# A change to a kernel

A Trainium2 kernel in raw Bass. Each change is traced through the code before it is run; then its result is given, and at the end why.

## The inputs

The reference program's inputs, by name, type and shape:

~~~text
x: float32 [64, 32, 512]
ctx_768: float32 [64, 257, 384]
L0_xattn_Wq: float32 [512, 1024]
L0_xattn_Wk: float32 [384, 1024]
L0_xattn_Wv: float32 [384, 1024]
L0_xattn_Wo: float32 [1024, 512]
L0_xattn_bo: float32 [512]
L0_attn_Wq: float32 [512, 1024]
L0_attn_Wk: float32 [512, 1024]
L0_attn_Wv: float32 [512, 1024]
L0_attn_Wo: float32 [1024, 512]
L0_attn_rel_bias_emb: float32 [32, 16]
L0_ffn_clip_x: float32 [1]
L0_ffn_clip_down: float32 [1]
L0_ffn_w_gate: float32 [1408, 512]
L0_ffn_w_up: float32 [1408, 512]
L0_ffn_w_down: float32 [512, 1408]
~~~

## The kernel

This version passes the check below. Parts that the changes do not touch are left out, as marked.

~~~python
from contextlib import ExitStack
import concourse.bass as bass
import numpy as np
from concourse import mybir
ALU = mybir.AluOpType
ACT = mybir.ActivationFunctionType
F32 = mybir.dt.float32
F32R = mybir.dt.float32r
BF16 = mybir.dt.bfloat16
I32 = mybir.dt.int32
AX_X = mybir.AxisListType.X
P = 128
EPS = 1e-5
# ... lines 14 to 86 left out
def self_units(group_chunks):
# ... lines 88 to 90 left out
    for s in range(4):
        for j in range(8):
            if j:
                u.append((("Q", s, j), ("q0", "q1")[j % 2]))
            if j:
                u += [(("SC", s, j - 1, par), ("s0", "s1")[par]) for par in range(2)]
            u.append((("K", s, j), ("o0", "o1")[j % 2]))
            if j in CHUNK_AT and CHUNK_AT.index(j) < group_chunks[s]:
                u += [(("GUT", chunk), "t1")] if chunk < 11 else [(("DT", chunk - 11, 0), "t1"), (("DT", chunk - 11, 1), "t0")]
                chunk += 1
        u.append((("V2", s, 0, 0), "q0"))
        u += [(("SC", s, 7, par), ("s0", "s1")[par]) for par in range(2)]
        u += [(("V2", s, 0, 1), "q1"), (("V2", s, 1, 0), "q0"), (("V2", s, 1, 1), "q1")]
        for i in range(4):
            u += [(("A2", s, i, b), ("s0", "s1", "o0", "o1")[b]) for b in range(4)]
            if i == 0:
                u.append((("V2", s, 2, 0), "q0"))
            if i == 1:
# ... lines 109 to 120 stand in the diff
    return [(("XQ", 0), "q0"), (("XQ", 1), "q1")]
def gate_up_units(last=False):
    u = [((w, i), (("s0", "s1", "t0"), ("o0", "o1", "t1"))[w == "U"][i % 3]) for i in range(11) for w in "GU"]
    return u + (x_units() if not last else [])
def down_units():
    u = []
    for n in range(4):
        u += [(("DN", n, m), (("q0", "q1", "t0", "t1"), ("s0", "s1", "o0", "o1"))[n % 2][m]) for m in range(4)]
    u.append((("DN", 3, 4), "q0"))
# ... lines 130 to 136 left out
def build_kernel(nc, x, ctx_768, Wq, Wk, Wv, Wo, bo, a_Wq, a_Wk, a_Wv, a_Wo, rel_emb, clip_x, clip_down,
                 w_gate, w_up, w_down, out):
    NB, SQ, D = x.shape
    SK, DC = ctx_768.shape[1:]
    INNER = Wq.shape[1]
    HEADS, DH = 16, 64
    assert INNER == HEADS * DH and SQ == 32 and SK == 2 * P + 1
    TOK = NB * SQ
    TILES = TOK // P
    KD, KC, KI = D // P, DC // P, INNER // P
# ... lines 147 to 156 left out
    x1_dram = out_rows
    ctx = ExitStack()
    with ctx:
        def sem(name):
            return ctx.enter_context(nc.semaphore(name))
# ... lines 162 to 170 left out
        zero, minus_half = constants[:, 0:1], constants[:, 4:8]
# ... lines 172 to 175 left out
        X_BUFS = sb.where["x_two"]
        x_out4 = nc.alloc_sbuf_tensor_at("x_out4", [P, 4, D], F32, offset=X_BUFS)
        group_stats = sb("group_stats", [P, 4, 6], F32)
        group_ln = sb("group_ln", [P, 6, 4], F32)
        tiny = sb("tiny", [P, 16], F32)
        clips = sb("clips", [P, 2], F32)
        xmax = sb("xmax", [P, TILES], F32)
        PHASES = sb.at
        GROUP = 4
        GROUPS = TILES // GROUP
# ... lines 186 to 238 left out
        w2_raw, w2_low, w2_high = {}, {}, {}
# ... lines 240 to 257 left out
        w_stage = nc.alloc_sbuf_tensor_at("w_stage", [P, 2, D], F32, offset=spare.at)
        wd_stage = spare("wd_stage", [P, HID], F32)
        w_nat = nc.alloc_sbuf_tensor_at("w_nat", [P, 2, D], BF16, offset=spare.at)
        wd_nat = spare("wd_nat", [P, HID], BF16)
        w_turned = spare("w_turned", [P, FC, P], BF16)
        aT2 = sb("aT2", [P, 2, KI, P], F32R)
        assert spare.at <= sb.at
        bias = sb("bias", [P, HEADS, SQ], F32)
        x_res2 = sb("x_res2", [P, D], F32)
        assert sb.at == CT0_AT
        xnT2 = sb("xnT2", [P, 2, KD, GROUP, P], F32R)
        mx2 = sb("mx2", [P, GROUP, HEADS], F32)
        sum2 = sb("sum2", [P, HEADS], F32)
        wrow = sb("wrow", [P, 8], F32)
        out_stats = sb("out_stats", [P, GROUP, 6], F32)
        out_ln = sb("out_ln", [P, 6, GROUP], F32)
# ... lines 274 to 279 stand in the diff
        wd_dram = nc.dram_tensor("down_turned", [KD, P, HID], BF16, kind="Internal").ap()
        wgu_dram = nc.dram_tensor("gate_up_turned", [FC, P, 2 * KD * P], BF16, kind="Internal").ap()
        x2_all = nc.alloc_sbuf_tensor_at("x2_all", [P, TILES, D], F32, offset=PHASES)
        sb = Places(nc, PHASES)
        xn3_all = sb("xn3_all", [P, TILES, D], F32)
# ... lines 285 to 289 left out
        row = sb("row", [P, D], F32)
# ... lines 291 to 295 left out
        x_stage = spare("x_stage", [P, 4, D], F32)
# ... lines 297 to 312 left out
        s_xres = sem("x_res_loaded")
# ... lines 314 to 331 left out
        s_x3 = sem("x_normed_for_ffn")
# ... lines 333 to 368 left out
        s_rden = sem("inverse_sum_ready")
        s_scaled = sem("probs_scaled_by_act")
        s_normed = sem("probs_scaled_by_dve")
        s_ln2 = sem("output_norm_step")
        s_wgu = sem("gate_up_chunk_stored")
# ... lines 374 to 379 stand in the diff
            out = {b: 0 for b in BANKS}
            for units, times in lists:
                for b, n in numbered(units)[1].items():
                    out[b] += n * times
            return out
        class Stage:
            def __init__(self, start, sections):
                self.sections, self.end = {}, dict(start)
                for name, units, t0, turns in sections:
                    places, per = numbered(units)[0], total((units, 1))
                    at = {b: self.end[b] - per[b] * t0 for b in BANKS}
# ... lines 391 to 590 left out
        def pe_cross_tile(pe, t, section):
            begun, more = section != "first", section != "last"
# ... lines 593 to 633 left out
        def act_high(act, place, out, in_):
            ps, _ = full(act, place)
            nc.scalar.activation(out, in_(ps), ACT.Copy).then_inc(copied[place[0]], 1)
# ... lines 637 to 648 left out
        def act_group_qk(act, s, j):
            wait_slot(act, s, j)
            for c in range(KC):
                ps, free = full(act, project(("QK", s, j, c, 0)))
                nc.scalar.activation(staged[:, j % 4, :, 0, c * P:(c + 1) * P], tokens_of(ps), ACT.Copy).then_inc(free, 1)
# ... lines 654 to 657 left out
        def act_start_weights(act, r):
# ... lines 659 to 661 left out
            if r:
                ps, free = full(act, project(("RT",)))
                nc.scalar.activation(flat(rem_all[:]), ps[:, 0:KC * NB], ACT.Copy).then_inc(free, 1)
        def act_qk_high(act, t, rg):
            act.wait_ge(s_qraw, 16 * t + 16)
            nc.scalar.activation(qk[:, 0, rg, :, :, :].rearrange("p c b (h q) -> p h (c b) q", h=4),
                                 raw[:, :, rg, :].rearrange("p h (a q) -> p h a q", q=SQ), ACT.Copy).then_inc(s_qhi, 1)
# ... lines 669 to 718 left out
        def act_cross_tile(act, t, section):
            begun, more = section != "first", section != "last"
# ... lines 721 to 786 left out
        def dve_low(dve, place, split, out, high, in_):
            bk, _ = place
            dve.wait_ge(copied[bk], split[1] + 1)
            nc.vector.tensor_tensor(out, in_(bank[bk]), high.bitcast(F32), ALU.subtract).then_inc(drained[bk], 1)
        def project_low(dve, unit, out, high, in_):
            dve_low(dve, project(unit), SPLIT1(unit, 0, "project"), out, high, in_)
        class Chain:
            def __init__(self, dve, done, counter=s_dve):
                self.dve, self.done, self.n, self.counter = dve, done, 0, counter
            def step(self, ins):
                ins.then_inc(self.counter, 1)
                self.n += 1
            def link(self, ins):
                self.step(ins)
                self.dve.wait_ge(self.counter, self.done + self.n)
# ... lines 802 to 816 left out
        def pool_first_self_norm(pool):
            G = nc.gpsimd
            mean, var = (first_self[:, 0:2 * GROUP].rearrange("p (t a) -> p t a", a=2)[:, :, k] for k in range(2))
            wide, root = (first_self[:, k * GROUP:(k + 1) * GROUP] for k in (2, 3))
            pool.wait_ge(s_lnp, steps_before(GROUPS) + FIRST_SELF_STEPS)
            G.tensor_scalar(wide, var, EPS, None, ALU.add).then_inc(s_root, 1)
            pool.wait_ge(s_root, 1)
            G.tensor_tensor(root, wide, minus_half, ALU.pow).then_inc(s_root, 1)
            pool.wait_ge(s_root, 2)
            for i in range(GROUP):
                G.tensor_scalar(x_in2[:, i, :], x_in2[:, i, :], mean[:, i:i + 1], root[:, i:i + 1], ALU.subtract,
                                ALU.mult).then_inc(s_xp, 1)
# ... lines 829 to 837 left out
        def rsqrt_of(ch, stats, ln, tiles):
# ... lines 839 to 841 left out
            mean, spread, var, half, r, y = (ln[:, i, tiles] for i in range(6))
# ... lines 843 to 859 left out
        def dve_group_norm(dve, s, x, out):
            for i in range(GROUP):
                nc.vector.tensor_scalar(out[:, i, :], x[:, i, :], group_ln[:, 0, i:i + 1], group_ln[:, 4, i:i + 1],
                                        ALU.subtract, ALU.mult).then_inc(s_xp, 1)
# ... lines 864 to 867 left out
        def dve_group_q(dve, s, j):
            bk, _ = project(("Q", s, j))
            dve.wait_ge(copied[bk], SPLIT1(("Q", s, j), 0, "project")[1] + 1)
            nc.vector.scalar_tensor_tensor(flat(qT[:, 1, j, :, :]), bank[bk][:], QSCALE, flat(qT[:, 0, j, :, :]).bitcast(F32),
                                           ALU.mult, ALU.subtract).then_inc(drained[bk], 1)
        def dve_group_qk(dve, s, j):
            wait_slot(dve, s, j)
            for c in range(KC):
                ps, free = full(dve, project(("QK", s, j, c, 1)))
                nc.vector.tensor_copy(staged[:, j % 4, :, 1, c * P:(c + 1) * P], tokens_of(ps)).then_inc(free, 1)
        def dve_wq_low(dve, h):
            part = WQ_PARTS[h]
            dve.wait_ge(s_wqhi, h + 1)
            nc.vector.tensor_tensor(wq[:, 1, :, part], wq_raw[:, :, part], wq[:, 0, :, part].bitcast(F32),
                                    ALU.subtract).then_inc(s_wqlo, 1)
# ... lines 883 to 886 left out
        def dve_qk_low(dve, t, rg, section=None):
# ... lines 888 to 891 left out
            nc.vector.tensor_tensor(part[1], raw[:, :, rg, :].rearrange("p h (a q) -> p h a q", q=SQ), part[0].bitcast(F32),
                                    ALU.subtract).then_inc(s_qlo, 1)
# ... lines 894 to 934 left out
        def dve_wo_low(dve, k):
            dve.wait_ge(s_wohi, k + 1)
            nc.vector.tensor_tensor(wo_quarter(wo_low, k), wo_quarter(wo_raw, k), wo_quarter(wo_high, k).bitcast(F32),
                                    ALU.subtract).then_inc(s_wolo, 1)
# ... lines 939 to 945 left out
        def dve_attended(dve, t, b, m, section):
            if m == 0:
                dve.wait_ge(s_last, 4 * t + b)
            ps, free = full(dve, U1(("PV", b, m), t, section))
            nc.vector.tensor_scalar(oT[:, m, :, (b - 1) % 4, :], ps[:].rearrange("p (s q) -> p s q", q=SQ),
                                    c_last[:, (b - 1) % 2, m:m + 1], None, ALU.add).then_inc(free, 1)
        def dve_x_out(dve, t, section):
            ps, free = full(dve, U1(("WO",), t, section))
            dve.wait_ge(s_xb, t)
            dve.wait_ge(s_out, 16 * t)
            nc.vector.tensor_tensor(x_out[:], ps[:], x_res[:], ALU.add).then_inc(free, 1)
        def dve_cross_tile(dve, t, section):
            begun, more = section != "first", section != "last"
            def row_max(b, rg):
                ps, _ = full(dve, U1(("S", b, rg), t, section))
                nc.vector.tensor_reduce(nmax[:, rg:rg + 1], ps[:, 0:SK], AX_X, ALU.max, negate=True).then_inc(s_max, 1)
# ... lines 962 to 964 left out
            def norm(b, rg):
                dve.wait_ge(s_rden, 16 * t + (4 * b + rg + 1))
                nc.vector.tensor_scalar(probs[b % 2][:, rg, 0:2 * P], probs[b % 2][:, rg, 0:2 * P], rden[:, rg:rg + 1], None,
                                        ALU.mult).then_inc(s_normed, 1)
# ... lines 969 to 1051 left out
        def pool_less_last(pool, t, b):
# ... lines 1053 to 1055 left out
            nc.gpsimd.tensor_tensor(c_raw[i][:], c_raw[i][:], row_, ALU.subtract).then_inc(s_sub, 1)
        def pool_split(pool, t, b, section):
# ... lines 1058 to 1067 left out
            G = nc.gpsimd
            G.tensor_tensor(flat(c_nat[i][:, 0, :, :]), flat(c_raw[i][:]), zero.to_broadcast([P, 2 * DC]),
                            ALU.add).then_inc(s_chi, 1)
            pool.wait_ge(s_chi, 4 * t + (b + 1))
            G.tensor_tensor(c_nat[i][:, 1, :, :], c_raw[i][:], c_nat[i][:, 0, :, :].bitcast(F32),
                            ALU.subtract).then_inc(s_nat, 1)
        def pool_bias(pool, t):
            pool.wait_ge(s_wvo, 32)
            pool.wait_ge(s_xres, 16 * t)
            nc.gpsimd.tensor_tensor(x_res[:], x_res[:], bo_all[:], ALU.add).then_inc(s_xb, 1)
        def pool_qk_low(pool, t, rg):
            pool.wait_ge(s_qhi, 4 * t + (rg + 1))
            part = [qk[:, i, rg, :, :, :].rearrange("p c b (h q) -> p h (c b) q", h=4) for i in range(2)]
            nc.gpsimd.tensor_tensor(part[1], raw[:, :, rg, :].rearrange("p h (a q) -> p h a q", q=SQ),
                                    part[0].bitcast(F32), ALU.subtract).then_inc(s_qlo, 1)
# ... lines 1083 to 1103 left out
        def load_ctx(sp, batch, ahead):
# ... lines 1105 to 1107 left out
            last = keys[:, 2 * P:SK, :].rearrange("a k d -> (a k) d").to_broadcast([P, DC])
            sp.dma_start(last_row[ahead % 2][:], last).then_inc(s_ctx[ahead % 2], 16)
# ... lines 1110 to 1115 left out
        def sp_project_all(sp):
# ... lines 1117 to 1165 left out
            sp.dma_start(bo_all[:], bo.rearrange("(a n) -> a n", a=1).to_broadcast([P, D])).then_inc(s_wvo, 16)
            sp.dma_start(x_res[:], rows(x_rows, 0)).then_inc(s_xres, 16)
# ... lines 1168 to 1170 left out
        def sp_cross_tile(sp, t, section):
            more = section != "last"
# ... lines 1173 to 1189 left out
            sp.dma_start(x_res[:], rows(x_rows, t)).then_inc(s_xres, 16)
# ... lines 1191 to 1203 left out
        def own(unit):
            return U2(unit, 0, "self")
# ... lines 1206 to 1243 left out
        def pe_self_v(pe, s, i, n):
            if (s, i, n) == (0, 0, 0):
                pe.wait_ge(s_wlow, 6)
            ps, done = empty(pe, own(("V2", s, i, n)))
            w = (w2_high["v"], w2_low["v"])
            for k in range(KD):
                for part, moving in PARTS:
                    m = pe.matmul(ps[:], xnT2[:, part, k, i, :], w[moving][:, k, 512 * n:512 * (n + 1)],
                                  start=(k, part, moving) == (0, 0, 0), stop=(k, part) == (KD - 1, 1))
            m.then_inc(done, 1)
        def pe_self_attended(pe, s, i):
            pe.wait_ge(s_pd, GROUP * s + i + 1)
            for n in range(2):
                taken(pe, own(("V2", s, i, n)))
            places = [empty(pe, own(("A2", s, i, b))) for b in range(4)]
            for head in range(HEADS):
                d, j = slice(64 * (head % 2), 64 * (head % 2) + 64), head // 2
                for b in range(4):
                    r = slice(SQ * b, SQ * b + SQ)
                    m = pe.matmul(places[b][0][d, j * SQ:(j + 1) * SQ], v2[i % 2][r, head * DH:(head + 1) * DH],
# ... lines 1264 to 1281 stand in the diff
                for part, chunks in enumerate((range(8), range(8, FC))):
                    ps, done = empty(pe, own(("DT", c - FC, part)))
                    for k in chunks:
                        m = pe.transpose(bf16_blocks(ps, 2 * D)[:, k % 8, :], wd_nat[:, k * P:(k + 1) * P], ident16[:])
                    m.then_inc(done, 1)
                return
            ps, done = empty(pe, own(("GUT", c)))
            for w in range(2):
                for k in range(KD):
                    m = pe.transpose(bf16_blocks(ps, 2 * D)[:, KD * w + k, :], w_nat[:, w, k * P:(k + 1) * P], ident16[:])
# ... lines 1292 to 1296 left out
        def pe_self_all(pe):
            pe.wait_ge(s_id16, 1)
            pe.wait_ge(s_emb, 16 * (KPB + 1))
            ps, done = empty(pe, own(("BIAS",)))
            for k in range(SQ // KPB):
# ... lines 1302 to 1304 left out
            for s in range(GROUPS):
# ... lines 1306 to 1309 left out
                    pe_self_k(pe, s, j)
                    if chunk_at(s, j) is not None:
                        pe_turn_weights(pe, chunk_at(s, j))
                pe_self_v(pe, s, 0, 0)
                pe_self_scores(pe, s, 7)
# ... lines 1315 to 1331 stand in the diff
        def act_self_x(act, s):
            for i in range(GROUP):
                act_high(act, own(("XT", s, i)), xnT2[:, 0, :, i, :], lambda ps: ps[:].rearrange("p (k n) -> p k n", k=KD))
        def act_self_q(act, s, j):
            act_copy(act, own(("Q", s, j)), flat(q2[j % 2][:]))
        def act_self_k(act, s, j):
            act_copy(act, own(("K", s, j)), flat(k2[j % 2][:]))
        def act_self_v(act, s, i, n):
            act_copy(act, own(("V2", s, i, n)), v2[i % 2][:, 512 * n:512 * (n + 1)])
        def head_pairs(ps):
# ... lines 1342 to 1348 stand in the diff
        def act_round_weights(act, c):
            if c > FC:
                for part in range(2):
                    full(act, own(("DT", c - FC - 1, part)))
            elif c:
                full(act, own(("GUT", c - 1)))
# ... lines 1355 to 1367 left out
        def act_self_all(act):
            ps, free = full(act, own(("BIAS",)))
            nc.scalar.activation(bias[:].rearrange("p h k -> p k h"), ps[:].rearrange("p (k h) -> p k h", h=HEADS),
                                 ACT.Copy).then_inc(free, 1)
            for s in range(GROUPS):
# ... lines 1373 to 1382 left out
                act_self_v(act, s, 0, 0)
                act_self_v(act, s, 0, 1)
                act_exp(act, s, 0)
                act.wait_ge(s_wgu, 16 * sum(CHUNKS[:s + 1]))
                act_self_v(act, s, 1, 0)
                act_exp(act, s, 1)
                act_self_v(act, s, 1, 1)
                act_self_attended(act, s, 0)
                act_exp(act, s, 2)
                act_self_v(act, s, 2, 0)
                act_self_v(act, s, 2, 1)
# ... lines 1394 to 1403 stand in the diff
        def own_low(dve, unit, out, high, in_):
            dve_low(dve, own(unit), SPLIT2(unit, 0, "self"), out, high, in_)
        def dve_self_x(dve, s, tiles=range(GROUP)):
            for i in tiles:
                own_low(dve, ("XT", s, i), xnT2[:, 1, :, i, :], xnT2[:, 0, :, i, :],
                        lambda ps: ps[:].rearrange("p (k n) -> p k n", k=KD))
        def dve_self_scores(dve, s, j):
            if (s, j) == (0, 0):
                taken(dve, own(("BIAS",)))
            for par in range(2):
                head = 2 * j + par
                ps, free = full(dve, own(("SC", s, j, par)))
                nc.vector.tensor_tensor(pr2[:, :, head, :], ps[:, 0:GROUP * SQ].rearrange("p (t k) -> p t k", k=SQ),
                                        bias[:, head:head + 1, :].to_broadcast([P, GROUP, SQ]), ALU.add).then_inc(free, 1)
        def dve_self_max(dve, s, i, ch):
            V = nc.vector
            if i == 0:
                for par in range(2):
                    taken(dve, own(("SC", s, 7, par)))
            ch.link(V.tensor_reduce(mx2[:, i, :], pr2[:, i, :, :], AX_X, ALU.max))
            V.tensor_tensor(pr2[:, i, :, :], pr2[:, i, :, :],
                            mx2[:, i, :].rearrange("p (h a) -> p h a", a=1).to_broadcast([P, HEADS, SQ]),
                            ALU.subtract).then_inc(s_shift, 1)
        def dve_self_probs(dve, s, i, ch):
            V = nc.vector
            dve.wait_ge(s_exp, GROUP * s + i + 1)
            ch.link(V.tensor_reduce(sum2[:], pr2[:, i, :, :], AX_X, ALU.add))
            ch.link(V.reciprocal(sum2[:], sum2[:]))
            ch.link(V.tensor_tensor(pr2[:, i, :, :], pr2[:, i, :, :],
                                    sum2[:].rearrange("p (h a) -> p h a", a=1).to_broadcast([P, HEADS, SQ]), ALU.mult))
            if s or i > 1:
                for b in range(4):
                    full(dve, own(("A2",) + ((s, i - 2) if i > 1 else (s - 1, i + 2)) + (b,)))
            V.transpose(pT2[i % 2][:], pr2[:, i, :, :]).then_inc(s_pd, 1)
# ... lines 1438 to 1454 stand in the diff
            dve.wait_ge(s_ln2, ch2.n)
            rsqrt_of(ch2, out_stats, out_ln, tiles)
        def dve_short_rsqrt(dve, i, ch2):
            V = nc.vector
            mean, y, r, negative = (out_ln[:, k, i:i + 1] for k in (0, 5, 4, 3))
            dve.wait_ge(s_ln2, ch2.n)
            ch2.link(V.bn_aggr(last_stats[:, 0:2], out_stats[:, i, :]))
            ch2.step(V.tensor_scalar(mean, last_stats[:, 0:1], 1.0, None, ALU.mult))
            ch2.link(V.tensor_scalar(y, last_stats[:, 1:2], EPS, None, ALU.add))
            ch2.step(V.tensor_scalar(negative, y, -0.5, None, ALU.mult))
            ch2.link(V.tensor_scalar(r.bitcast(I32), y.bitcast(I32), -0.5, float(RSQRT_SEED), ALU.mult, ALU.add))
            for _ in range(3):
                ch2.link(V.scalar_tensor_tensor(y, r, negative, r, ALU.mult, ALU.mult))
                ch2.link(V.scalar_tensor_tensor(r, y, 1.5, r, ALU.add, ALU.mult))
        def dve_out_norm(dve, s, tiles, ch2):
            V = nc.vector
            last = s == GROUPS - 1
            for i in range(tiles.start, tiles.stop):
                t = GROUP * s + i
                dst = xn3_all[:, t, :] if last else x_out4[:, i, :]
                if not last:
                    dve.wait_ge(s_out, 16 * t + 16 * (TILES + 2))
                V.tensor_scalar(dst, x_out4[:, i, :], out_ln[:, 0, i:i + 1], out_ln[:, 4, i:i + 1], ALU.subtract,
                                ALU.mult).then_inc(s_x3, 1)
            for i in range(tiles.start, tiles.stop):
                t = GROUP * s + i
# ... lines 1481 to 1486 stand in the diff
            return V.tensor_scalar(out, data, -128.0, ROUND, ALU.max, ALU.add)
        def clamp_rounded(data):
            return nc.vector.tensor_scalar(data, data, ROUND + 127.0, ROUND - 128.0, ALU.min, ALU.max)
        def dve_gate_up_weights(dve, c, ch):
            V = nc.vector
            if c >= FC:
                n = c - FC
                dve.wait_ge(s_down_raw, 16 * n + 16)
                ch.link(V.tensor_reduce(wrow[:, 0:1], wd_stage[:], AX_X, ALU.max, apply_absolute_value=True))
                ch.link(V.tensor_scalar(wrow[:, 2:3], wrow[:, 0:1], 1.0 / 127.0, None, ALU.mult))
                ch.step(V.tensor_scalar(down_scale[:, n:n + 1], wrow[:, 2:3], 1.0, None, ALU.mult))
# ... lines 1498 to 1501 left out
            ch.link(V.tensor_reduce(wrow[:, 0:2], w_stage[:], AX_X, ALU.max, apply_absolute_value=True))
            ch.link(V.tensor_scalar(wrow[:, 2:4], wrow[:, 0:2], 1.0 / 127.0, None, ALU.mult))
# ... lines 1504 to 1510 left out
        def dve_turned(dve, c):
# ... lines 1512 to 1514 left out
            for part, unit in enumerate(units):
                ps, free = full(dve, own(unit))
                k = FC - 8 if part else 8
                nc.vector.tensor_scalar(w_turned[:, 8 * part:8 * part + k, :], bf16_blocks(ps, 2 * D)[:, 0:k, :], 1.0, None,
                                        ALU.mult).then_inc(free, 1)
        def dve_weight(dve, name):
            for h in range(2):
                raw_, high, low = (halves(a)[h] for a in (w2_raw[name], w2_high[name], w2_low[name]))
                dve.wait_ge(s_whigh, 2 * "qkvo".index(name) + h + 1)
                nc.vector.tensor_tensor(low, raw_, high.bitcast(F32), ALU.subtract).then_inc(s_wlow, 1)
        def dve_self_all(dve):
            ch, ch2 = Chain(dve, 0, s_dve), Chain(dve, 0, s_ln2)
            for s in range(GROUPS):
                more = s < GROUPS - 1
                for j in range(8):
# ... lines 1530 to 1544 left out
                    if j == 7 and more:
# ... lines 1546 to 1553 left out
                dve_self_probs(dve, s, 0, ch)
                dve_self_max(dve, s, 2, ch)
                dve.wait_ge(s_wgu, 16 * sum(CHUNKS[:s + 1]))
                dve_self_attended(dve, s, 0)
                dve_self_probs(dve, s, 1, ch)
                dve_self_max(dve, s, 3, ch)
# ... lines 1560 to 1582 stand in the diff
        def load_chunk(sp, c):
            if c >= FC:
                sp.dma_start(wd_stage[:], rows(w_down, c - FC)).then_inc(s_down_raw, 16)
                return
            for w, src in enumerate((w_gate, w_up)):
                sp.dma_start(w_stage[:, w, :], rows(src, c)).then_inc(s_raw, 16)
        def store_turned(sp, c):
            if c < FC:
                taken(sp, own(("GUT", c)))
                sp.dma_start(wgu_dram[c], w_turned[:, 0:2 * KD, :].rearrange("p k n -> p (k n)")).then_inc(s_wgu, 16)
            else:
                for part in range(2):
                    taken(sp, own(("DT", c - FC, part)))
                sp.dma_start(wd_dram[c - FC], w_turned[:].rearrange("p k n -> p (k n)")).then_inc(s_wgu, 16)
        def sp_self_all(sp):
# ... lines 1598 to 1601 left out
            for s in range(GROUPS):
                more = s < GROUPS - 1
                if more:
                    for i in range(GROUP):
                        full(sp, own(("XT", s, i)))
                    sp.wait_ge(s_out, 16 * (GROUP * (s + 2) + 1))
                    load_x1_group(sp, s + 1)
                sp.dma_start(x_res2[:], rows(x1_dram, GROUP * s)).then_inc(s_xres, 16)
                if s:
                    sp.wait_ge(s_x3, GROUP * s)
                    sp.wait_ge(s_ln2, (GROUP + 18 + GROUP) * s)
                    sp.dma_start(xn3_dram[s - 1], x_out4[:].rearrange("p t d -> p (t d)")).then_inc(s_x3st, 16)
                first = sum(CHUNKS[:s])
                for c in range(first, first + CHUNKS[s]):
                    if c + 1 < first + CHUNKS[s]:
                        sp.wait_ge(s_wround, c + 1)
                        load_chunk(sp, c + 1)
                    store_turned(sp, c)
                for i in range(GROUP):
# ... lines 1621 to 1635 stand in the diff
        def on_scalar(n, p):
            return n >= 2 and p >= 3
        def tokens(half):
            return slice(2 * half, 2 * half + 2)
        def pe_x(pe, half, n, section, turn):
            pe.wait_ge(s_xround, 2 * turn + (half + 1))
            ps, done = empty(pe, U3(("XQ", half), n, section))
            for k in range(KD):
                for t in range(2):
                    m = pe.transpose(bf16_blocks(ps, 2 * D)[:, 2 * k + t, :], xq_nat[:, 2 * half + t, k * P:(k + 1) * P],
                                     ident16[:])
            m.then_inc(done, 1)
        def pe_gate_up(pe, n, section):
            for b in ("q0", "q1"):
# ... lines 1650 to 1695 left out
        def act_x_scale(act, half, turn):
# ... lines 1697 to 1699 left out
            nc.scalar.activation(x_stage[:, tokens(half), :], later[:, bass.ds(4 * turn, 2), :], ACT.Copy,
                                 scale=tiny[:, 7:8], bias=ROUND).then_inc(s_xscaled, 1)
# ... lines 1702 to 1705 left out
        def act_x_take(act, half, n, section, turn):
            ps, free = full(act, U3(("XQ", half), n, section))
# ... lines 1708 to 1711 left out
            nc.scalar.activation(dst, bf16_blocks(ps, 2 * D).rearrange("p (k t) n -> p k (t n)", t=2),
                                 ACT.Copy).then_inc(free, 1)
        def act_gate_up(act, n, section):
            for i in range(FC):
                empty(act, U3(("U", i), n, section))
                ps, free = full(act, U3(("G", i), n, section))
                nc.scalar.activation(silu[i % 4][:], ps[:], ACT.Silu, scale=gu_scale[:, i:i + 1]).then_inc(free, 1)
# ... lines 1719 to 1725 left out
        def act_ffn(act):
            act.wait_ge(s_clip, 32)
            nc.scalar.activation(tiny[:, 0:2], clips[:], ACT.Exp, scale=-1.0).then_inc(s_sig, 1)
# ... lines 1729 to 1731 left out
            act.wait_ge(s_x3back, 16)
            act.wait_ge(s_step3, INPUT_SCALE_AT)
            late = tokens(1)
            nc.scalar.activation(x_stage[:, late, :], xn3_all[:, late, :], ACT.Copy, scale=tiny[:, 7:8],
                                 bias=ROUND).then_inc(s_x1, 1)
            act.wait_ge(s_x1, 1)
            nc.scalar.activation(xq_nat[:, late, :], x_stage[:, late, :], ACT.Copy, bias=-ROUND).then_inc(s_x1, 1)
            act_x_take(act, 1, 0, "first", 0)
# ... lines 1740 to 1745 stand in the diff
            act.wait_ge(s_step3, HIDDEN_SCALE_AT)
            for n in range(NCH):
                for p, (i0, i1) in enumerate(PIECES):
                    if (n, p) != (0, 0):
                        data = h_all[:, n, i0:i1, :]
                        nc.scalar.activation(data, data, ACT.Copy, scale=tiny[:, 11:12], bias=ROUND).then_inc(s_hscaled, 1)
# ... lines 1752 to 1757 left out
        def rounded_to_bf16(out, data, link):
            V = nc.vector
            link(V.tensor_scalar(out, data, -ROUND, 127.0, ALU.add, ALU.min))
            return V.tensor_scalar(out, out, -128.0, None, ALU.max)
        def dve_first_x(dve, ch):
# ... lines 1763 to 1768 left out
            ps, free = full(dve, U3(("XQ", 0), 0, "first"))
            V.tensor_copy(xqT[:, :, 0:256], bf16_blocks(ps, 2 * D).rearrange("p (k t) n -> p k (t n)", t=2)).then_inc(free, 1)
        def dve_gate_up(dve, n, section):
# ... lines 1772 to 1779 left out
            for i in range(FC):
# ... lines 1781 to 1783 left out
                ps, free = full(dve, U3(("U", i), n, section))
                V.scalar_tensor_tensor(h_of(i), ps[:], gu_scale[:, FC + i:FC + i + 1], silu[i % 4][:], ALU.mult,
                                       ALU.mult).then_inc(free, 1)
# ... lines 1787 to 1796 left out
        def dve_ffn(dve):
            V = nc.vector
            ch = Chain(dve, 0, s_step3)
            V.tensor_reduce(tiny[:, 4:5], xmax[:], AX_X, ALU.max).then_inc(s_amax, 1)
            dve.wait_ge(s_sig, 1)
            ch.link(V.tensor_scalar(tiny[:, 2:4], tiny[:, 0:2], 1.0, None, ALU.add))
            ch.link(V.reciprocal(tiny[:, 2:4], tiny[:, 2:4]))
            dve.wait_ge(s_amax_all, 1)
            ch.link(V.tensor_scalar(tiny[:, 6:7], tiny[:, 5:6], tiny[:, 2:3], 1.0 / 127.0, ALU.mult, ALU.mult))
            ch.link(V.reciprocal(tiny[:, 7:8], tiny[:, 6:7]))
# ... lines 1807 to 1812 stand in the diff
            assert ch.n == BEFORE_LOOP3
            with dve.Fori(0, NCH - 1) as n:
                dve_gate_up(dve, n, "loop")
            dve_gate_up(dve, NCH - 1, "last")
            ch = Chain(dve, BEFORE_LOOP3, s_step3)
            dve.wait_ge(s_hmax, NCH)
            V.tensor_reduce(tiny[:, 8:9], hmax[:].rearrange("p a b -> p (a b)"), AX_X, ALU.max).then_inc(s_amax, 1)
            dve.wait_ge(s_amax_all, 2)
            ch.link(V.tensor_scalar(tiny[:, 10:11], tiny[:, 9:10], tiny[:, 3:4], 1.0 / 127.0, ALU.mult, ALU.mult))
            ch.link(V.reciprocal(tiny[:, 11:12], tiny[:, 10:11]))
# ... lines 1823 to 1834 left out
            def scaled(k, m):
                ps, free = full(dve, U3(("DN", k, m), 0, "down"))
                if k >= 2:
                    dve.wait_ge(s_store[k % 2][m], 16)
                V.tensor_tensor(y_sb[k % 2][m][:], ps[:], row[:], ALU.mult).then_inc(free, 1)
            def summed(k, m):
                y = y_sb[k % 2][m]
                taken(dve, U3(("DN", k, m), 0, "down"))
                V.tensor_tensor(y[:], y[:], x2_all[:, 4 * k + m, :], ALU.add).then_inc(s_o, 1)
# ... lines 1844 to 1867 left out
            for half in range(2):
                part, place = slice(256 * half, 256 * half + 256), U3(("DN", 3, 3 + half), 0, "down")
                ps, free = full(dve, place)
                if half == 0:
                    dve.wait_ge(s_store[1][3], 16)
                V.tensor_tensor(y[:, part], ps[:, 0:256], row[:, part], ALU.mult).then_inc(free, 1)
                taken(dve, place)
                V.tensor_tensor(y[:, part], y[:, part], x2_all[:, TILES - 1, part], ALU.add).then_inc(s_o, 1)
        def pool_ffn(pool):
            G = nc.gpsimd
            pool.wait_ge(s_amax, 1)
            G.partition_all_reduce(tiny[:, 5:6], tiny[:, 4:5], P, bass.bass_isa.ReduceOp.max).then_inc(s_amax_all, 1)
            pool.wait_ge(s_amax, 2)
            G.partition_all_reduce(tiny[:, 9:10], tiny[:, 8:9], P, bass.bass_isa.ReduceOp.max).then_inc(s_amax_all, 1)
        def sp_ffn(sp):
            sp.wait_ge(s_out, 16 + 32 * TILES)
            sp.wait_ge(s_xscaled, 2 * (NCH - 1))
            sp.wait_ge(s_xround, 2)
            sp.dma_start(x2_all[:], x1_dram.rearrange("(t p) d -> p t d", p=P)).then_inc(s_x2, 16)
# ... lines 1887 to 1890 left out
            for half in range(2):
                part = slice(256 * half, 256 * half + 256)
                sp.wait_ge(s_o, TILES + half)
                sp.dma_start(rows(out_rows, TILES - 1)[:, part], y_sb[1][3][:, part]).then_inc(s_store[half][3], 16)
# ... lines 1895 to 1899 left out
        def _(sp):
# ... lines 1901 to 1903 left out
            sp_cross_tile(sp, TILES - 1, "last")
# ... lines 1905 to 1907 left out
            sp_x1(sp, TILES, "tail")
# ... lines 1909 to 1911 left out
        def _(pool):
            G = nc.gpsimd
            G.memset(zero, 0.0).then_inc(s_const, 1)
            G.memset(minus_half, -0.5).then_inc(s_const, 1)
            pool.wait_ge(s_const, 2)
            pool_first_tile(pool)
            with pool.Fori(1, TILES - 1) as t:
                pool_cross_tile(pool, t, "loop")
            pool_cross_tile(pool, TILES - 1, "last")
# ... lines 1921 to 1926 stand in the diff
            for b in BANKS:
                pe.sem_inc(drained[b], 1)
            pe.wait_ge(s_ident, 16)
            pe_project_all(pe)
            pe_cross_tile(pe, 0, "first")
            with pe.Fori(1, TILES - 1) as t:
                pe_cross_tile(pe, t, "loop")
            pe_cross_tile(pe, TILES - 1, "last")
# ... lines 1935 to 1938 left out
        def _(act):
            act_project_all(act)
            act_cross_tile(act, 0, "first")
            with act.Fori(1, TILES - 1) as t:
                act_cross_tile(act, t, "loop")
            act_cross_tile(act, TILES - 1, "last")
# ... lines 1945 to 1954 left out
            dve_cross_tile(dve, TILES - 1, "last")
# ... lines 1956 to 1961 left out
def kernel(**inputs):
# ... lines 1963 to 1968 left out
    for name in _INS:
        a = _np.ascontiguousarray(inputs[name])
        arrays[f"in_{name}_dram"] = a
        args.append(nc.dram_tensor(f"in_{name}_dram", a.shape, _mybir.dt.from_np(a.dtype), kind="ExternalInput").ap())
    shape = inputs['x'].shape
    args.append(nc.dram_tensor("out_0_dram", shape, _mybir.dt.float32, kind="ExternalOutput").ap())
# ... lines 1975 to 1977 left out
~~~

## The check

Each version is built for the chip and then run in the instruction-level simulator with its race detector on. The run must end, and the outputs must be finite and agree with the reference within bounds. A version can fail by a data race, a semaphore race, a deadlock, NaN or inf, wrong values, a read of memory that it has not written, or a refusal by the build. The simulator fills memory that was never written with NaN and refuses most reads of bytes that still belong to an earlier tile.

## Change 1, to the kernel above

~~~diff
--- before.py
+++ after.py
@@ -109,12 +109,14 @@
                 u.append((("V2", s, 3, 0), "q0"))
             if i == 2 and s < 3:
                 u += [(("XT", s + 1, k), ("t1", "q0", "q1", "o0")[k]) for k in range(4)]
+            if i == 2 and s == 3:
+                u.append((("V2", s, 3, 1), "q1"))
             if i == 3 and s < 3:
                 u.append((("Q", s + 1, 0), "q0"))
-            u.append((("WO2", s, i), "t0"))
+            u.append((("WO2", s, i), "t1" if (s, i) == (3, 3) else "t0"))
             if i == 0:
                 u.append((("V2", s, 2, 1), "q1"))
-            if i == 1:
+            if i == 1 and s < 3:
                 u.append((("V2", s, 3, 1), "q1"))
     return u
 def x_units():
@@ -274,6 +276,8 @@
         last_stats = sb("last_stats", [P, 2], F32)
         gu_wscale = sb("gu_wscale", [P, 2, FC], F32)
         down_scale = sb("down_scale", [P, NCH], F32)
+        x_res_last = nc.alloc_sbuf_tensor_at("x_res_last", [P, 2, D], F32, offset=PHASES + GROUP * D * 4)
+        aT2_last = nc.alloc_sbuf_tensor_at("aT2_last", [P, 2, KI, P], F32R, offset=PHASES + 2 * GROUP * D * 4)
         chosen = nc.alloc_sbuf_tensor_at("chosen", [P, SQ // KPB, P], F32, offset=CT1_AT)
         emb = nc.alloc_sbuf_tensor_at("emb", [P, KPB * HEADS], F32, offset=CT1_AT + P * SQ // KPB * 4)
         xn3_dram = nc.dram_tensor("normed_for_ffn", [GROUPS - 1, P, GROUP * D], F32, kind="Internal").ap()
@@ -374,6 +378,10 @@
         s_wguback = sem("gate_up_back")
         s_x3st = sem("normed_for_ffn_stored")
         s_x3back = sem("normed_for_ffn_back")
+        s_x3later = sem("later_normed_for_ffn_back")
+        s_xres_last = sem("x_res_of_last_two_tiles_loaded")
+        s_lstat = sem("last_tile_stats")
+        s_lroot = sem("last_tile_root")
         s_wohi = sem("wo_high_ready")
         s_wolo = sem("wo_low_ready")
         def total(*lists):
@@ -1264,18 +1272,21 @@
                                   pT2[i % 2][r, head, :], start=True, stop=True)
                     if head == HEADS - 1:
                         m.then_inc(places[b][1], 1)
-        def pe_self_out(pe, s, i):
+        def attended_of(s, i):
+            return aT2_last if (s, i) == (GROUPS - 1, GROUP - 1) else aT2
+        def pe_self_out(pe, s, i, ks=range(KI)):
             if (s, i) == (0, 0):
                 pe.wait_ge(s_wlow, 8)
             ps, done = empty(pe, own(("WO2", s, i)))
-            w = (w2_high["o"], w2_low["o"])
+            w, a = (w2_high["o"], w2_low["o"]), attended_of(s, i)
             for b in range(4):
                 taken(pe, own(("A2", s, i, b)))
-            for k in range(KI):
+            for k in ks:
                 for part, moving in PARTS:
-                    m = pe.matmul(ps[:], aT2[:, part, k, :], w[moving][:, k, :],
+                    m = pe.matmul(ps[:], a[:, part, k, :], w[moving][:, k, :],
                                   start=(k, part, moving) == (0, 0, 0), stop=(k, part) == (KI - 1, 1))
-            m.then_inc(done, 1)
+            if ks[-1] == KI - 1:
+                m.then_inc(done, 1)
         def pe_turn_weights(pe, c):
             pe.wait_ge(s_wround, c + 1)
             if c >= FC:
@@ -1315,17 +1326,25 @@
                 pe_self_v(pe, s, 0, 1)
                 pe_self_v(pe, s, 1, 0)
                 pe_self_v(pe, s, 1, 1)
-                for i in range(GROUP):
+                last = s == GROUPS - 1
+                for i in range(2 if last else GROUP):
                     pe_self_attended(pe, s, i)
                     if i < 2:
                         pe_self_v(pe, s, i + 2, 0)
-                    if i == 2 and s < GROUPS - 1:
+                    if i == 2:
                         pe_self_x(pe, s + 1)
-                    if i == 3 and s < GROUPS - 1:
+                    if i == 3:
                         pe_self_q(pe, s + 1, 0)
                     pe_self_out(pe, s, i)
-                    if i < 2:
+                    if i == 0 or (i == 1 and not last):
                         pe_self_v(pe, s, i + 2, 1)
+                if last:
+                    pe_self_attended(pe, s, 2)
+                    pe_self_v(pe, s, 3, 1)
+                    pe_self_out(pe, s, 2, range(KI // 2))
+                    pe_self_attended(pe, s, 3)
+                    pe_self_out(pe, s, 2, range(KI // 2, KI))
+                    pe_self_out(pe, s, 3)
         def act_copy(act, place, out):
             ps, free = full(act, place)
             nc.scalar.activation(out, ps[:], ACT.Copy).then_inc(free, 1)
@@ -1342,7 +1361,7 @@
             return ps[:, 0:KI * SQ].rearrange("p (j q) -> p j q", q=SQ)
         def act_self_attended(act, s, i):
             for b in range(4):
-                act_high(act, own(("A2", s, i, b)), aT2[:, 0, :, SQ * b:SQ * b + SQ], head_pairs)
+                act_high(act, own(("A2", s, i, b)), attended_of(s, i)[:, 0, :, SQ * b:SQ * b + SQ], head_pairs)
         def act_exp(act, s, i):
             act.wait_ge(s_shift, GROUP * s + i + 1)
             nc.scalar.activation(pr2[:, i, :, :], pr2[:, i, :, :], ACT.Exp).then_inc(s_exp, 1)
@@ -1394,10 +1413,13 @@
                 act_exp(act, s, 3)
                 act_self_attended(act, s, 1)
                 act_self_v(act, s, 3, 0)
-                act_self_v(act, s, 3, 1)
+                if s < GROUPS - 1:
+                    act_self_v(act, s, 3, 1)
                 act_self_attended(act, s, 2)
                 if s < GROUPS - 1:
                     act_self_x(act, s + 1)
+                else:
+                    act_self_v(act, s, 3, 1)
                 act_self_attended(act, s, 3)
                 if s < GROUPS - 1:
                     act_self_q(act, s + 1, 0)
@@ -1438,17 +1460,23 @@
         def dve_self_attended(dve, s, i):
             for b in range(4):
                 q = slice(SQ * b, SQ * b + SQ)
-                own_low(dve, ("A2", s, i, b), aT2[:, 1, :, q], aT2[:, 0, :, q], head_pairs)
+                a = attended_of(s, i)
+                own_low(dve, ("A2", s, i, b), a[:, 1, :, q], a[:, 0, :, q], head_pairs)
         def dve_self_out(dve, s, i, ch2):
             V = nc.vector
             t = GROUP * s + i
             ps, free = full(dve, own(("WO2", s, i)))
-            dve.wait_ge(s_xres, 16 * t + 16 * (TILES + 1))
+            if t < TILES - 2:
+                dve.wait_ge(s_xres, 16 * t + 16 * (TILES + 1))
+                res = x_res2[:]
+            else:
+                dve.wait_ge(s_xres_last, 16)
+                res = x_res_last[:, t - (TILES - 2), :]
             if t == 0:
                 dve.wait_ge(s_out, 16 * (TILES + 1))
             if s and i == 0:
                 dve.wait_ge(s_x3st, 16 * s)
-            V.tensor_tensor(x_out4[:, i, :], ps[:], x_res2[:], ALU.add).then_inc(free, 1)
+            V.tensor_tensor(x_out4[:, i, :], ps[:], res, ALU.add).then_inc(free, 1)
             taken(dve, own(("WO2", s, i)))
             ch2.step(V.bn_stats(out_stats[:, i, :], x_out4[:, i, :]))
         def dve_out_rsqrt(dve, tiles, ch2):
@@ -1481,6 +1509,29 @@
                 dst = xn3_all[:, t, :] if last else x_out4[:, i, :]
                 dve.wait_ge(s_x3, t + 1)
                 ch2.step(V.tensor_reduce(xmax[:, t:t + 1], dst, AX_X, ALU.max, apply_absolute_value=True))
+        def dve_last_max(dve, ch2):
+            V = nc.vector
+            i, t = GROUP - 1, TILES - 1
+            mean, root, ends = out_ln[:, 0, i:i + 1], out_ln[:, 4, i:i + 1], tiny[:, 12:14]
+            dve.wait_ge(s_ln2, ch2.n)
+            V.bn_aggr(last_stats[:, 0:2], out_stats[:, i, :]).then_inc(s_lstat, 1)
+            ch2.step(V.tensor_reduce(tiny[:, 12:13], x_out4[:, i, :], AX_X, ALU.max))
+            ch2.step(V.tensor_reduce(tiny[:, 13:14], x_out4[:, i, :], AX_X, ALU.min))
+            dve.wait_ge(s_ln2, ch2.n)
+            dve.wait_ge(s_lroot, 2)
+            ch2.link(V.tensor_scalar(ends, ends, last_stats[:, 0:1], root, ALU.subtract, ALU.mult))
+            ch2.link(V.tensor_reduce(xmax[:, t:t + 1], ends, AX_X, ALU.max, apply_absolute_value=True))
+        def dve_last_norm(dve):
+            i, t = GROUP - 1, TILES - 1
+            nc.vector.tensor_scalar(xn3_all[:, t, :], x_out4[:, i, :], last_stats[:, 0:1], out_ln[:, 4, i:i + 1],
+                                    ALU.subtract, ALU.mult).then_inc(s_x3, 1)
+        def pool_last_root(pool):
+            i = GROUP - 1
+            wide, root = out_ln[:, 3, i:i + 1], out_ln[:, 4, i:i + 1]
+            pool.wait_ge(s_lstat, 1)
+            nc.gpsimd.tensor_scalar(wide, last_stats[:, 1:2], EPS, None, ALU.add).then_inc(s_lroot, 1)
+            pool.wait_ge(s_lroot, 1)
+            nc.gpsimd.tensor_tensor(root, wide, minus_half[:, 0:1], ALU.pow).then_inc(s_lroot, 1)
         def clamp(data, inverse, out, link):
             V = nc.vector
             link(V.tensor_scalar(data, data, inverse, 127.0, ALU.mult, ALU.min))
@@ -1560,23 +1611,26 @@
                 dve_self_out(dve, s, 0, ch2)
                 dve_self_attended(dve, s, 1)
                 dve_self_probs(dve, s, 2, ch)
-                dve_self_out(dve, s, 1, ch2)
-                if not more:
+                if more:
+                    dve_self_out(dve, s, 1, ch2)
+                    dve_self_attended(dve, s, 2)
+                    dve_self_x(dve, s + 1)
+                    dve_self_probs(dve, s, 3, ch)
+                    dve_self_out(dve, s, 2, ch2)
+                    dve_self_attended(dve, s, 3)
+                    dve_self_out(dve, s, 3, ch2)
+                else:
+                    dve_self_probs(dve, s, 3, ch)
+                    dve_self_out(dve, s, 1, ch2)
+                    dve_self_attended(dve, s, 2)
                     dve_out_rsqrt(dve, slice(0, 2), ch2)
-                dve_self_attended(dve, s, 2)
-                if more:
-                    dve_self_x(dve, s + 1)
-                dve_self_probs(dve, s, 3, ch)
-                dve_self_out(dve, s, 2, ch2)
-                dve_self_attended(dve, s, 3)
-                if not more:
                     dve_out_norm(dve, s, slice(0, 2), ch2)
+                    dve_self_attended(dve, s, 3)
+                    dve_self_out(dve, s, 2, ch2)
                     dve_short_rsqrt(dve, 2, ch2)
                     dve_out_norm(dve, s, slice(2, 3), ch2)
-                dve_self_out(dve, s, 3, ch2)
-                if not more:
-                    dve_short_rsqrt(dve, 3, ch2)
-                    dve_out_norm(dve, s, slice(3, 4), ch2)
+                    dve_self_out(dve, s, 3, ch2)
+                    dve_last_max(dve, ch2)
             dve.wait_ge(s_ln2, ch2.n)
         def load_x1_group(sp, s):
             sp.dma_start(x_in2[:], x1_dram[s * WIDE:(s + 1) * WIDE, :].rearrange("(t p) d -> p t d", p=P)).then_inc(s_xin, 16)
@@ -1621,15 +1675,18 @@
                     t = GROUP * s + i
                     taken(sp, own(("WO2", s, i)))
                     sp.dma_start(rows(x1_dram, t), x_out4[:, i, :]).then_inc(s_out, 16)
-                    if i < GROUP - 1:
+                    if i < GROUP - 1 and (more or i == 0):
                         sp.dma_start(x_res2[:], rows(x1_dram, t + 1)).then_inc(s_xres, 16)
                     if not more and i == 0:
+                        sp.dma_start(x_res_last[:], x1_dram[(TILES - 2) * P:, :].rearrange("(t p) d -> p t d", p=P)).then_inc(s_xres_last, 16)
                         sp.wait_ge(s_wgu, 16 * (FC + KD))
                         sp.dma_start(wdT[:].rearrange("p c k n -> p c (k n)"), wd_dram.rearrange("c p n -> p c n")).then_inc(s_wguback, 16)
                         sp.dma_start(wguT[:].rearrange("p c w k n -> p c (w k n)"), wgu_dram.rearrange("c p n -> p c n")).then_inc(s_wguback, 16)
                         sp.wait_ge(s_x3st, 16 * (GROUPS - 1))
-                        sp.dma_start(xn3_all[:, 0:GROUP * (GROUPS - 1), :].rearrange("p (s t) d -> p s (t d)", t=GROUP),
-                                     xn3_dram.rearrange("s p n -> p s n")).then_inc(s_x3back, 16)
+                        sp.dma_start(xn3_all[:, 0:GROUP, :].rearrange("p t d -> p (t d)"), xn3_dram[0]).then_inc(s_x3back, 16)
+                    if not more and i == GROUP - 1:
+                        sp.dma_start(xn3_all[:, GROUP:GROUP * (GROUPS - 1), :].rearrange("p (s t) d -> p s (t d)", t=GROUP),
+                                     xn3_dram[1:].rearrange("s p n -> p s n")).then_inc(s_x3later, 16)
                 if more:
                     load_chunk(sp, first + CHUNKS[s])
         PIECES = ((0, 1), (1, 3), (3, 5), (5, 8), (8, FC))
@@ -1740,6 +1797,8 @@
             act_copy(act, U3(("ROW",), 0, "first"), row[:])
             act.wait_ge(s_gu, 1)
             act.wait_ge(s_out, 16 + 32 * TILES)
+            act.wait_ge(s_x3later, 16)
+            act.wait_ge(s_x3, TILES)
             with act.Fori(0, NCH - 1) as n:
                 act_gate_up(act, n, "loop")
             act_gate_up(act, NCH - 1, "last")
@@ -1807,6 +1866,7 @@
             dve.wait_ge(s_x3back, 16)
             assert ch.n == INPUT_SCALE_AT
             dve_first_x(dve, ch)
+            dve_last_norm(dve)
             V.tensor_scalar(gu_scale[:], gu_wscale[:].rearrange("p w c -> p (w c)"), tiny[:, 6:7], None,
                             ALU.mult).then_inc(s_gu, 1)
             dve.wait_ge(s_gu, 1)
@@ -1921,6 +1981,7 @@
             full(pool, U1(("S", 3, 3), TILES - 1, "last"))
             G.memset(emb[:], 0.0).then_inc(s_blocks, 1)
             pool_bias(pool, TILES)
+            pool_last_root(pool)
             pool_ffn(pool)
         @block.tensor
         def _(pe):
~~~

### Trace

1. The hunks in order.
- `self_units`: for s=3, ("V2",3,3,1) on q1 moves from i=1 to i=2; ("WO2",3,3) moves from t0 to t1.
- New SBUF aliases `x_res_last` at PHASES+GROUP·D·4 and `aT2_last` at PHASES+2·GROUP·D·4.
- New semaphores s_x3later, s_xres_last, s_lstat, s_lroot.
- `pe_self_out` takes `ks` and reads `attended_of(s, i)`.
- PE order for the last group: A2, V(3,1), half of WO2(2), A3, the other half, WO2(3).
- ACT writes aT2_last for (3,3); `act_self_v(3,3,1)` moves after attended 2.
- DVE writes the low part of aT2_last; `dve_self_out` reads x_res_last for t=14,15.
- New `dve_last_max`, `dve_last_norm`, `pool_last_root`.
- DVE order for the last group changes.
- SP: two x_res2 loads go, the x_res_last load comes, the xn3_all load is split in two.
- ACT waits on s_x3later and s_x3; DVE calls `dve_last_norm`; Pool calls `pool_last_root`.

2. Shapes. A WO2 bank `ps[:]` adds into `x_out4[:, i, :]`, so D=512; `self_units` has 4 groups, TILES=16; KI=8. x_res_last covers PHASES+8192..12288. aT2_last is 2·8·128·4=8192 bytes at PHASES+16384..24576. `xn3_all` is first in the FFN layout: tile t at PHASES+2048t. So x_res_last overlays tiles 4,5 and aT2_last tiles 8..11. The self-stage buffers at those addresses are in left-out lines 186 to 257.

3. Bank order on q1 for s=3. The last units: V2(1,1), V2(2,1), V2(3,1), unchanged in sequence. PE issues V(3,1) after A2. ACT drains it after attended 2. ACT attended 2 needs A2 and aT2 free; V(3,1) needs q1 drained of V2(2,1), done earlier. No cycle on q1.

4. v2[1] write-after-read: `act_self_v(3,3,1)` overwrites what A(3,1) read; ACT has passed `full` on the A2(3,1) banks in attended 1. `pe_self_attended(3,3)` has `taken` on both V2(3,3,n). Ordered both ways.

5. Who orders the writes of aT2 for tile 2 after WO2(3,1) reads it? PE issues A2 after WO2(1); matmuls complete in program order according to the Trainium skill, TensorE page, and ACT waits on A2's done, DVE on ACT's copy. For tile 3, A3 now precedes the second half of WO2(2), which still reads aT2; `attended_of` sends tile 3 to aT2_last, so that hazard is removed.

6. The split WO2(2). Half one: k=0..3, start at k=0, no increment because `ks[-1]` is 3. A3 writes s0,s1,o0,o1 with start=True; the Trainium skill, PSUM page, says first_mm clears only the bank holding the output, so t0 keeps its bits. Half two waits `empty` and `taken` again on counts already met, stops at k=7 and increments done once. t0 count agrees with one unit.

7. Deadlock test for the last group. PE A2 needs s_pd for tile 2, given by `dve_self_probs(2)`. DVE `dve_self_probs(3)` waits `full` on A2(3,1), done, and s_exp=16; `act_exp(3,3)` precedes attended 1 on ACT. `dve_self_out(1)` needs WO2(1), which needs dve attended 1, earlier. PE half one needs taken A2(3,2,b), from dve attended 2, before any DVE wait on A3. PE A3 needs `empty` banks (same) and V(3,1) copied. DVE attended 3 needs ACT attended 3 after A3; `dve_self_out(2)` needs half two, which depends on nothing later. WO2(3) on t1 needs dve attended 3. Every wait is reachable.

8. s_xres counts. t<14 waits 16t+16·17 as before; loads for t=12 (group start) and t=13 (i==0) remain. t=14,15 wait s_xres_last≥16, one DMA on a fresh semaphore. Whether a later wait on s_xres expects the two dropped loads lies in left-out lines; none is printed.

9. x1_dram rows 14,15: the new load reads them on SP. Read after write: those rows came from the cross stage, and SP waited `s_out, 16*(GROUP*(s+2)+1)` at s=2, that is 16·17. Write after read: stores of rows 14,15 follow `taken(WO2(3,2))`, whose DVE add waited s_xres_last. Closed by that wait.

10. Overlays with xn3_all. The first load now covers tiles 0..3, bytes 0..8192, a subset of the earlier range. The later load covers 8192..24576 and is issued after `taken(sp, WO2(3,3))`. That DVE add read x_res_last[1], the add for t=14 was taken one trip earlier, and its `full` implies PE finished reading aT2_last. Both overlays are dead by then.

11. Are the old self-stage buffers under x_res_last and aT2_last dead? The earlier code overwrote 0..24576 by DMA after taken WO2(3,0), s_wgu and s_x3st. The x_res_last load sits after taken WO2(3,0) but before `s_wgu` and `s_x3st`. DVE and ACT waited `s_wgu, 16*sum(CHUNKS[:s+1])` before attended 0 of s=3, and `dve_self_out(3,0)` waits `s_x3st, 16*s`=48 before the add that SP takes. Both conditions therefore precede the load. ACT's write to aT2_last follows A3, after WO2(3,1) and after ACT's s_wgu wait; s_x3st guards xn3_dram and x_out4.

12. last_stats. `dve_short_rsqrt(2)` writes it, reads it by step then link, and later links wait ch2.n. `dve_last_max` waits `s_ln2, ch2.n`, covering those and bn_stats of tile 3, before bn_aggr. Pool reads column 1 after s_lstat≥1. DVE reads column 0 after s_lroot≥2, which follows s_lstat transitively.

13. Pool writes out_ln[:,3,3] and [:,4,3]. Earlier DVE uses in group 2 precede bn_aggr through ch2 waits. `pool.wait_ge(s_lroot, 1)` separates the two Pool ops; add with EPS and pow against minus_half on SBUF operands appear legal, with shape [P,1] on both inputs. Pool reaches this after `pool_bias`; the first self norm must run earlier in Pool order, in unprinted lines, and s_amax comes later than s_lroot. No cycle shown.

14. tiny[:,12:14] is written by the two reduces before reading; printed FFN code uses columns 0..11. Normalisation with positive root is monotone, so max|(x−mean)·root| is attained at the max or min: xmax[15] is the same value. The final link orders it before the dve_ffn reduce. SP's s_ln2 constant applies only to s≤3 on earlier groups, unchanged.

15. `dve_last_norm` writes xn3_all tile 15 (30720..32768), as the old code did earlier. It reads x_out4[3], last_stats and out_ln in the FFN. x_out4 lies below PHASES. last_stats and out_ln lie far above in self layout; whether wdT, wguT, xq_nat or xqT overlay them is in left-out lines. s_x3 reaches 16 here; ACT waits for it and s_x3later before its loop reading `later`. ACT has passed s_gu just before, so no cycle. `sp_ffn` overwrites x2_all after s_xscaled≥2(NCH−1), which follows both.

16. Weighing. No certain fault was found in the printed lines. The riskiest accesses are the x_res_last DMA, closed by `taken(sp, WO2)` with DVE's s_wgu and s_x3st waits, and the late read of last_stats and out_ln, whose overlay is unprinted. The forecast is a pass, with a data race through an overlay as the residual risk.

Verdict before the run: it passes the check (chance of passing: 66 in 100).

### Result

The version passed the check. It also gave the right result on a Trainium2 chip.

## Why change 1 passed

A near version failed with a semaphore race:

~~~text
SemaphoreRace: SP (I-715) increments semaphore 213:normed_for_ffn_back from 16 to 32 and is not ordered after Activation (I-9864)'s wait for it >= 16, which can be met by SP (I-708) (incremented it to 16) and also by this update: on hardware the wait may pass after either.
~~~

From that version to this one:

~~~diff
--- before.py
+++ after.py
@@ -379,4 +379,5 @@
         s_x3st = sem("normed_for_ffn_stored")
         s_x3back = sem("normed_for_ffn_back")
+        s_x3later = sem("later_normed_for_ffn_back")
         s_xres_last = sem("x_res_of_last_two_tiles_loaded")
         s_lstat = sem("last_tile_stats")
@@ -1686,5 +1687,5 @@
                     if not more and i == GROUP - 1:
                         sp.dma_start(xn3_all[:, GROUP:GROUP * (GROUPS - 1), :].rearrange("p (s t) d -> p s (t d)", t=GROUP),
-                                     xn3_dram[1:].rearrange("s p n -> p s n")).then_inc(s_x3back, 16)
+                                     xn3_dram[1:].rearrange("s p n -> p s n")).then_inc(s_x3later, 16)
                 if more:
                     load_chunk(sp, first + CHUNKS[s])
@@ -1797,5 +1798,5 @@
             act.wait_ge(s_gu, 1)
             act.wait_ge(s_out, 16 + 32 * TILES)
-            act.wait_ge(s_x3back, 32)
+            act.wait_ge(s_x3later, 16)
             act.wait_ge(s_x3, TILES)
             with act.Fori(0, NCH - 1) as n:
~~~

The change split the reload of `xn3_all` into two SP DMAs. The first, `xn3_dram[0]`, is issued at `i == 0`; the second, `xn3_dram[1:]`, only after `taken(sp, own(("WO2", s, i)))` at `i == GROUP - 1`, which keeps it off `x_res_last` and `aT2_last` while they are in use.

The fragile point is how the two signal completion. `act.wait_ge(s_x3back, 16)` and `dve.wait_ge(s_x3back, 16)` mean "the first four tiles have landed". In the near version the second DMA also ended in `then_inc(s_x3back, 16)`. The message names the pair: SP I-715 raises the count from 16 to 32 and is not ordered after Activation I-9864's wait for 16, which I-708 also meets. Before the change a single DMA fed `s_x3back`, so 16 had one meaning.

The rule is in the message, and the Trainium skill, "DMA: Bandwidth & Descriptors", agrees: engines post their increments independently, so a later DMA's early completions can fill a shared count before the earlier DMA has landed. Stale tiles on a chip: not run.

The passing version ends the second DMA in `then_inc(s_x3later, 16)` and waits with `act.wait_ge(s_x3later, 16)`. Each semaphore has one producer and one value.

The trace in hindsight. Steps 10 and 15 covered the split reload: the later load follows `taken(sp, WO2(3,3))`, and ACT waits on `s_x3later` and `s_x3`. No step tested why `s_x3later` must be separate from `s_x3back`, the fault of the near version; step 16 ranked other accesses as riskiest.

Steps 2, 8, 11, 13 and 15 rested on left-out lines: the buffers under the overlays, later `s_xres` waits, Pool's order, what overlays `last_stats` and `out_ln`. Step 11 argued from the old DMA without seeing those buffers. The pass and the right result on the chip settle these doubts for those runs.

To carry over. When one DMA is split in two and an existing wait for 16 on its semaphore stays, check that the second DMA either increments its own semaphore or is issued only after that wait has passed or after the first DMA's full increment has been waited for.
